# Transformer block: causal attention followed by expert-choice mixture of experts

A Trainium2 kernel in raw Bass, and a series of changes to it. Each change is traced through the code, then its result is given.

The attention part handles eight sequences of 512 tokens, and every engine walks the same list of stages from `steps()`, doing only its own share of each stage. The tensor engine writes projections, scores and transposes to PSUM banks; the scalar and vector engines empty them, gpsimd builds constants, masks and remainders, and SP moves data between HBM and SBUF. `qk` results are cut into three bfloat16 parts, written to `part_d` and read back as the stacked operands `kst` and `qst`. Tokens are picked for each of eight experts and gathered, partly during the attention part, and a second part runs both expert layers and adds the results into `acc_d`. Within each part, order between engines comes from hand-written semaphores, with rings such as `ST_RING`, `N_RING` and `PT_RING` deciding how far a producer may run ahead.

## The inputs

The reference program's inputs, by name, type and shape:

~~~text
L0_attn_x: float32 [8, 512, 256]
L0_attn_W_key: float32 [256, 256]
L0_attn_W_query: float32 [256, 256]
L0_attn_W_value: float32 [256, 256]
L0_attn_W_proj: float32 [256, 256]
L0_ffn_router_w: float32 [8, 256]
L0_ffn_w1: float32 [8, 256, 1024]
L0_ffn_b1: float32 [8, 1024]
L0_ffn_w2: float32 [8, 1024, 256]
L0_ffn_b2: float32 [8, 256]
~~~

## The kernel

This version passes the check below. Parts that the changes do not touch are left out, as marked.

~~~python
import numpy as np
import concourse.bass as bass
from concourse import mybir
from contextlib import ExitStack
F32 = mybir.dt.float32
F32R = mybir.dt.float32r
BF16 = mybir.dt.bfloat16
I32 = mybir.dt.int32
U32 = mybir.dt.uint32
ALU = mybir.AluOpType
ACT = mybir.ActivationFunctionType
AX = mybir.AxisListType
P = 128
B, T, C = 8, 512, 256
H, D = 16, 16
E, HID = 8, 1024
CAP = int(T * 2.0 / E) + 1
KC = C // P
TT = T // P
KH = HID // P
PAIRS = H // 2
GROUPS = H // 4
VW = 32
BIG_NEG = -1.0e30
EPS = 1e-5
S_SCALE = float(C) ** -1 * float(D) ** -0.5
O_SCALE = float(C) ** -0.5 * float(C) ** -0.5
K_PARTS = (0, 0, 1, 1, 0, 2)
Q_PARTS = (0, 1, 0, 1, 2, 0)
K_RUNS = ((0, 2, 0, 0), (2, 2, 1, 0), (4, 2, 0, 2))
Q_RUNS = ((0, 2, 0, 1), (2, 2, 0, 1), (4, 1, 2, 0), (5, 1, 0, 0))
KQ = len(K_PARTS) * D
KM = KQ + 3
ST_UNITS = (((0, 0, 0),), ((0, 1, 0), (0, 3, 384)), ((0, 2, 0), (1, 2, 256)), ((1, 0, 0),), ((1, 1, 0), (1, 3, 384)))
UP = len(ST_UNITS)
ST_AT = {(h, kb): (u, c) for u, unit in enumerate(ST_UNITS) for h, kb, c in unit}
N_UNITS = [u for h0 in (0, H // 2) for u in
           [(3, h0 + h, 1) for h in range(8)] + [(2, h0 + h, 1) for h in range(8)] +
           [(1, h0 + h, 2) for h in range(0, 8, 2)] + [(0, h0 + h, 4) for h in range(0, 8, 4)]]
NU = len(N_UNITS)
N_QUARTER = NU // 4
ST_RING, N_RING, PT_RING = 2, 3, 4
STAGES = (
    (0, 0, "res", 0, 0), (0, 0, "stack", 1, 1), (0, 2, "qk", 2, 0), (0, 6, "qk", 2, 1), (0, 8, "onorm", -1, 2),
    (1, 1, "onorm", -1, 3), (1, 3, "ot", -1, 0), (1, 4, "ot", -1, 1), (1, 6, "qk", 2, 2), (1, 8, "proj", -1, 0),
    (1, 9, "proj", -1, 1),
    (2, 0, "stack", 2, 0), (2, 1, "onorm", 0, 0), (2, 2, "qk", 2, 3), (2, 4, "v", 2, 0), (2, 6, "x1", -1, 0),
    (2, 7, "v", 2, 1), (2, 9, "x1t", -1, 0),
    (3, 0, "nmcut", 1, 0), (3, 1, "onorm", 0, 1), (3, 2, "nm", 1, 0), (3, 3, "x1t", -1, 1), (3, 5, "logit", -1, 0), (3, 7, "split", 3, 0),
    (3, 9, "score", -1, 0),
)
EARLY = 6
ROUNDS = -(-CAP // 8)
ROUND_AT = [(B - 1, 2 + 3 * n) for n in range(13)] + [(B, n) for n in (1, 9, 12, 14)]
STARTED = [(-2, stage, n) for stage in ("qk", "v", "stack") for n in range(4)]
AV_PLACES = (4, 5, 6, 7)
BY_ACT = ("qk", "v", "nm", "ot", "x1t")
BY_DVE = ("onorm", "proj", "logit", "pick", "picked")
def steps():
    for i in range(-3, B + 1):
        for g in range(4):
            nat_b, nat_0 = (i + 2, 0) if g == 3 else (i + 1, (g + 1) * N_QUARTER)
            for k in range(10):
                if 0 <= i < B:
                    yield "st", i, (2 * g) * UP + k
                if 0 <= nat_b < B:
                    for n in range(N_QUARTER * k // 10, N_QUARTER * (k + 1) // 10):
                        yield "nat", nat_b, nat_0 + n
                group = i * GROUPS + g - 1
                if k in AV_PLACES and 0 <= group < B * GROUPS:
                    yield "av", group, AV_PLACES.index(k)
                if (i, g, k) == (-2, 0, 0):
                    for stage, n in (("qk", 0), ("qk", 1), ("stack", 0), ("v", 0), ("qk", 2), ("qk", 3), ("v", 1)):
                        yield stage, 0, n
                for gg, kk, stage, ahead, n in STAGES:
                    if (gg, kk) == (g, k) and 0 <= i + ahead < B and (i, stage, n) not in STARTED:
                        yield stage, i + ahead, n
                place = 10 * g + k
                if (i, place) == (B - 1, 1):
                    yield "pick", 0, 0
                if (i, place) in ROUND_AT:
                    yield "round", 0, ROUND_AT.index((i, place))
                if (i, place) == (B, 16):
                    yield "picked", 0, 0
                    yield "fetch", 0, 0
def numbers(stages):
    return {x: n for n, x in enumerate(x for x in steps() if x[0] in stages)}
def pick_round(nc, link, pool, best, at, r):
    src, eight = pool[r % 2], slice(8 * r, 8 * r + 8)
    link(nc.vector.max(best[:, eight], src[:, :]))
    link(nc.vector.max_index(at[:, eight], best[:, eight], src[:, :]))
    if r + 1 < ROUNDS:
        link(nc.vector.match_replace(pool[(r + 1) % 2][:, :], best[:, eight], src[:, :], -1.0))
def attention(nc, ctx, xt_d, x_d, wqkv_d, wp_d, rw_d, x1_d, acc_d, ident, scores, chosen, w1_d, w2_d, ahead):
    def sb(name, shape, dt):
        return ctx.enter_context(nc.sbuf_tensor(name, shape, dt))
    def pb(name, shape, dt=F32):
        return ctx.enter_context(nc.psum_tensor(name, shape, dt))
    def sem(name):
        return ctx.enter_context(nc.semaphore(name))
# ... lines 101 to 181 left out
    scored = sem("scored")
    best_ready = sem("best_ready")
    left_in = sem("left_in")
    bases = sem("bases")
    part_d = nc.dram_tensor("part_d", [2, 2, 3, D, H, T], BF16).ap()
    act_no, dve_no = numbers(BY_ACT), numbers(BY_DVE)
    def act_banks(stage, b):
        return ST_RING if stage in ("qk", "v") and b == 0 else 1
    def act_bank(stage, b, n):
        return st_ps[act_no[(stage, b, n)] % ST_RING] if act_banks(stage, b) > 1 else act_ps
    block = ctx.enter_context(nc.Block())
    @block.sync
    def _(sp):
        def load_xt(b):
            sp.dma_start(xt[:, :, :], xt_d[:, b * T:(b + 1) * T].rearrange("(k p) n -> p k n", p=P)).then_inc(xt_in, 16)
        sp.dma_start(pt[:, 0, 0:3, :], wqkv_d.rearrange("(k p) n -> p k n", p=P)).then_inc(w_in, 16)
        load_xt(0)
        sp.dma_start(wp[:, :, :], wp_d.rearrange("(k p) n -> p k n", p=P)).then_inc(wp_in, 16)
        sp.dma_start(rw[:, :, :], rw_d.rearrange("(k p) n -> p k n", p=P)).then_inc(wp_in, 16)
        for stage, b, n in steps():
            if stage == "split" and b + 1 < B:
                sp.wait_ge(x_split, b + 1)
                load_xt(b + 1)
            elif stage == "res":
                if b >= 2:
                    sp.wait_ge(x1_out, 32 * (b - 1))
                    sp.wait_ge(act_ready, act_no[("x1t", b - 2, 1)] + 1)
                sp.dma_start(res[:, b % 2, :, :], x_d[b * T:(b + 1) * T, :].rearrange("(t p) n -> p t n", p=P)).then_inc(res_in[b % 2], 16)
            elif stage == "qk":
                tile, which, half_ = 4 * b + n, n % 2, n // 2
                sp.wait_ge(qk_first, tile + 1)
                sp.wait_ge(qk_rest, tile + 1)
                if b >= 2:
                    sp.wait_ge(stack_in[half_][b % 2], 16 * (len(K_RUNS) + len(Q_RUNS)) * (b // 2))
                for part in range(3):
                    dst = part_d[which, b % 2, part, :, 8 * half_:8 * half_ + 8, :]
                    sp.dma_start(dst.rearrange("d h n -> h d n"), parts[:, tile % 2, part, :]).then_inc(parts_out[tile % 2], 16)
            elif stage == "stack":
                for parity in range(2):
                    sp.wait_ge(parts_out[parity], 48 * (2 * b + n + 1))
                if b >= 2:
                    sp.wait_ge(st_done, ((b - 2) * PAIRS + 4 * (n + 1)) * UP)
                for which, stack, runs in ((0, qst, Q_RUNS), (1, kst, K_RUNS)):
                    for at, count, first, step in runs:
# ... lines 226 to 228 left out
                        sp.dma_start(stack[at * D:(at + count) * D, b % 2, 8 * n:8 * n + 8, :],
                                     src.rearrange("i d h n -> i d (h n)")).then_inc(stack_in[n][b % 2], 16)
                if (b, n) == (B - 1, 1):
                    sp.wait_ge(x_split, B)
                    sp.wait_ge(qk_rest, 4 * B)
                    sp.dma_start(ahead["w1_raw"][:, :, :], w1_d[0].rearrange("(k p) n -> p k n", p=P)).then_inc(ahead["w1_in"], 16)
                    sp.dma_start(ahead["w2_raw"][:, :, :], w2_d[0].rearrange("(k p) n -> p k n", p=P)).then_inc(ahead["w2_in"], 16)
            elif stage == "nm":
                sp.wait_ge(act_free, act_no[(stage, b, n)] + 1)
                for at in range(3):
                    sp.dma_start(qst[KQ + at:KQ + at + 1, b % 2, :, :], nmt[at * H:(at + 1) * H, :]).then_inc(rows_in, 16)
            elif stage == "picked":
                sp.wait_ge(best_ready, 1)
# ... lines 242 to 248 left out
        sp.wait_ge(left_in, 32)
        sp.wait_ge(ahead["w1_in"], 16)
        sp.wait_ge(ahead["w2_in"], 16)
    @block.gpsimd
    def _(pool):
        made = [0]
        def link(ins):
            made[0] += 1
            ins.then_inc(pool_step, 1)
            pool.wait_ge(pool_step, made[0])
        link(nc.gpsimd.memset(ident[:, :], 0.0))
        link(nc.gpsimd.affine_select(out=ident[:, :], in_=ident[:, :], compare_op=ALU.not_equal, fill=1.0, base=0,
                                     pattern=[[-1, P]], channel_multiplier=1))
        nc.gpsimd.tensor_copy(ident_b[:, :], ident[:, :]).then_inc(consts, 1)
        link(nc.gpsimd.memset(tri[:, :, :], 0.0))
        nc.gpsimd.affine_select(out=tri[:, :, :], in_=tri[:, :, :], compare_op=ALU.is_ge, fill=BIG_NEG, base=0,
                                pattern=[[0, 4], [-1, P]], channel_multiplier=1).then_inc(consts, 1)
        link(nc.gpsimd.memset(half[:, :], -0.5))
        nc.gpsimd.iota(base_i[:, :], pattern=[[T, EARLY]], base=0, channel_multiplier=0).then_inc(bases, 1)
        for stage, b, n in steps():
            if stage == "st":
                pool.wait_ge(exp_done, (b * PAIRS * UP) + n + 1)
                pair, u = n // UP, n % UP
                tiles = [c // P for _, _, c in ST_UNITS[u]]
                x = pt[:, (b * PAIRS + pair) % PT_RING, u, :].rearrange("p (j q) -> p j q", q=P)
                x = x[:, tiles[0]:tiles[-1] + 1:max(1, tiles[-1] - tiles[0]), :]
                nc.gpsimd.affine_select(out=x, in_=x, compare_op=ALU.is_ge, fill=0.0, base=0,
                                        pattern=[[0, len(tiles)], [1, P]], channel_multiplier=-1).then_inc(masked, 1)
            elif stage == "qk" and b:
                tile = 4 * b + n
                pool.wait_ge(qk_first, tile + 1)
                pool.wait_ge(act_free, act_no[(stage, b, n)] + 1)
                pool.wait_ge(qk_rest, tile)
                pool.wait_ge(parts_out[tile % 2], 48 * (tile // 2))
                link(nc.gpsimd.tensor_tensor(qk_r[:, :], qk_f[:, tile % 2, :], parts[:, tile % 2, 0, :], ALU.subtract))
                link(nc.gpsimd.tensor_tensor(parts[:, tile % 2, 1, :], qk_f[:, tile % 2, :], parts[:, tile % 2, 0, :], ALU.subtract))
                nc.gpsimd.tensor_tensor(parts[:, tile % 2, 2, :], qk_r[:, :], parts[:, tile % 2, 1, :], ALU.subtract).then_inc(qk_rest, 1)
            elif stage == "split":
                pool.wait_ge(x_hi, b + 1)
                nc.gpsimd.tensor_tensor(xt_lo[:, :, :], xt[:, :, :], xt_hi[:, :, :].bitcast(F32), ALU.subtract).then_inc(x_split, 1)
                if b == 0:
                    link(nc.gpsimd.memset(vaug[:, :, :, :, D:VW], 0.0))
                    nc.gpsimd.memset(vaug[:, :, :, :, D:D + 1], 1.0).then_inc(consts, 1)
                    pool.wait_ge(consts, 3)
                    two_ones = float(np.array([0x3F803F80], np.uint32).view(np.float32)[0])
                    nc.gpsimd.memset(kst[KQ:KM, :, :, :].rearrange("p a h n -> p (a h n)").bitcast(F32), two_ones).then_inc(consts, 1)
                    pool.wait_ge(consts, 4)
            elif stage == "x1":
                pool.wait_ge(var_ready, b + 1)
                nc.gpsimd.tensor_tensor(rstd[:, :], ve[:, :], half[:, :], ALU.pow).then_inc(rstd_ready, 1)
            elif stage == "fetch":
                pool.wait_ge(dve_free, dve_no[("picked", 0, 0)] + 1)
                pool.wait_ge(x1_out, 32 * EARLY)
                for q in range(2):
                    for at, j in enumerate(CHUNKS[q]):
                        nc.gpsimd.indirect_dma_start(ahead[f"tok{q}"][:, at, :], None, x1_d[0:EARLY * T, :],
                                                     bass.IndirectOffsetOnAxis(ap=chosen["tok_no"][:, j, 0:1], axis=0)).then_inc(ahead[f"tok_in{q}"], 16)
    @block.scalar
    def _(act):
        for stage, b, n in steps():
            if stage in BY_ACT:
                act.wait_ge(act_ready, act_no[(stage, b, n)] + 1)
            if stage == "st":
                at, slot = b * PAIRS * UP + n, b * PAIRS + n // UP
                act.wait_ge(st_done, at + 1)
                if n % UP == 0 and slot >= PT_RING:
                    act.wait_ge(av_done, (slot - PT_RING) // 2 + 1)
                nc.scalar.activation(pt[:, slot % PT_RING, n % UP, :], st_ps[at % ST_RING][:, :], ACT.Exp,
                                     scale=S_SCALE).then_inc(exp_done, 1)
            elif stage == "split":
                act.wait_ge(xt_in, 16 * (b + 1))
                if b >= 1:
                    act.wait_ge(act_ready, act_no[("v", b - 1, 1)] + 1)
                    act.wait_ge(x_split, b)
                nc.scalar.activation(xt_hi[:, :, :], xt[:, :, :], ACT.Copy).then_inc(x_hi, 1)
            elif stage == "av" and n == 3:
                act.wait_ge(av_done, b + 1)
                if b >= 2:
                    last = ("onorm", (b - 2) // GROUPS, (b - 2) % GROUPS)
                    act.wait_ge(dve_ready, dve_no[last] + 1)
                nc.scalar.activation(av_sb[:, b % 2, :], av_ps[:, :], ACT.Copy).then_inc(av_out, 1)
            elif stage == "qk":
                tile = 4 * b + n
                if tile >= 2:
                    act.wait_ge(qk_rest, tile - 1)
                    act.wait_ge(parts_out[tile % 2], 48 * (tile // 2))
                bank = act_bank(stage, b, n)
                nc.scalar.activation(parts[:, tile % 2, 0, :], bank[:, :], ACT.Copy).then_inc(qk_first, 1)
                nc.scalar.activation(qk_f[:, tile % 2, :], bank[:, :], ACT.Copy).then_inc(act_free, 1)
            elif stage == "v":
                if b == 0 and n == 0:
                    act.wait_ge(consts, 3)
                if b >= 3:
                    act.wait_ge(av_done, (b - 2) * GROUPS)
                src = act_bank(stage, b, n)[:, :].rearrange("p (t h d) -> p t h d", t=2, h=H)
                for t in range(2):
                    ins = nc.scalar.activation(vaug[:, b % 3, 2 * n + t, :, 0:D], src[:, t, :, :], ACT.Copy)
                ins.then_inc(act_free, 1)
            elif stage == "nm":
                if b >= 1:
                    act.wait_ge(rows_in, 48 * b)
                nc.scalar.activation(nmt[:, :], nm_ps[0:3 * H, 0:T], ACT.Copy).then_inc(act_free, 1)
            elif stage == "ot":
                if b >= 1:
                    act.wait_ge(dve_ready, dve_no[("proj", b - 1, 1)] + 1)
                nc.scalar.activation(o_t[:, n, :], act_ps[:, :], ACT.Copy).then_inc(act_free, 1)
            elif stage == "x1t":
                if b >= 1:
                    act.wait_ge(dve_ready, dve_no[("logit", b - 1, 0)] + 1)
                nc.scalar.activation(x1t[:, n, :], act_ps[:, :], ACT.Copy).then_inc(act_free, 1)
            elif stage == "logit":
                act.wait_ge(dve_free, dve_no[(stage, b, n)] + 1)
                if b >= 1:
                    act.wait_ge(scored, b)
                nc.scalar.activation(lge[:, :, :], lg[:, :, :], ACT.Exp).then_inc(lexp, 1)
    @block.vector
    def _(dve):
        made = [0]
        def link(ins):
            made[0] += 1
            ins.then_inc(dve_step, 1)
            dve.wait_ge(dve_step, made[0])
        dve.wait_ge(w_in, 16)
        raw = pt[:, 0, 0:3, :].rearrange("p a n -> p (a n)").rearrange("p (k n) -> p k n", k=KC)
        link(nc.vector.tensor_copy(w_hi[:, :, :], raw))
        nc.vector.tensor_tensor(w_lo[:, :, :], raw, w_hi[:, :, :].bitcast(F32), ALU.subtract).then_inc(w_split, 1)
        for stage, b, n in steps():
            if stage in BY_DVE:
                dve.wait_ge(dve_ready, dve_no[(stage, b, n)] + 1)
            if stage == "nat":
                qb, h0, heads = N_UNITS[n]
                at = b * NU + n
                dve.wait_ge(nat_done, at + 1)
                src = n_ps[at % N_RING][:, 0:heads * (qb + 1) * P].rearrange("p (h k) -> p h k", h=heads)
                nc.vector.tensor_reduce(out=nmax[:, b % 2, qb, h0:h0 + heads], in_=src, axis=AX.X, op=ALU.max, negate=True).then_inc(max_done, 1)
            elif stage == "qk" and b == 0:
                dve.wait_ge(qk_first, n + 1)
                dve.wait_ge(act_free, act_no[(stage, b, n)] + 1)
                if n:
                    dve.wait_ge(qk_rest, n)
                if n >= 2:
                    dve.wait_ge(parts_out[n % 2], 48 * (n // 2))
                link(nc.vector.tensor_tensor(qk_r[:, :], qk_f[:, n % 2, :], parts[:, n % 2, 0, :], ALU.subtract))
                link(nc.vector.tensor_tensor(parts[:, n % 2, 1, :], qk_f[:, n % 2, :], parts[:, n % 2, 0, :], ALU.subtract))
                nc.vector.tensor_tensor(parts[:, n % 2, 2, :], qk_r[:, :], parts[:, n % 2, 1, :], ALU.subtract).then_inc(qk_rest, 1)
            elif stage == "nmcut":
                dve.wait_ge(max_done, NU * (b + 1))
                if b >= 1:
                    dve.wait_ge(act_ready, act_no[("nm", b - 1, 0)] + 1)
                link(nc.vector.tensor_copy(nm3[:, :, 0, :], nmax[:, b % 2, :, :]))
                link(nc.vector.tensor_tensor(nmax_r[:, :, :], nmax[:, b % 2, :, :], nm3[:, :, 0, :], ALU.subtract))
                link(nc.vector.tensor_copy(nm3[:, :, 1, :], nmax_r[:, :, :]))
                nc.vector.tensor_tensor(nm3[:, :, 2, :], nmax_r[:, :, :], nm3[:, :, 1, :], ALU.subtract).then_inc(nm_parts, 1)
            elif stage == "onorm":
                src = dve_ps[:, :].rearrange("p (t j v) -> p t j v", t=TT, j=4)
                link(nc.vector.reciprocal(rden[:, :, :], src[:, :, :, D]))
                if b >= 1 and n == 0:
                    dve.wait_ge(act_ready, act_no[("ot", b - 1, 1)] + 1)
                dst = o_nat[:, :, 4 * D * n:4 * D * (n + 1)].rearrange("p t (j d) -> p t j d", j=4)
                nc.vector.tensor_tensor(dst, src[:, :, :, 0:D], rden[:, :, :].unsqueeze(3).to_broadcast([P, TT, 4, D]), ALU.mult).then_inc(dve_free, 1)
            elif stage == "proj":
                if n == 0:
# ... lines 411 to 429 left out
            elif stage == "x1":
                dve.wait_ge(rstd_ready, b + 1)
                for t in range(TT):
                    row = res[:, b % 2, t, :]
                    nc.vector.tensor_scalar(row, row, mv[:, t, 0:1], rstd[:, t:t + 1], ALU.subtract, ALU.mult).then_inc(x1_ready, 1)
            elif stage == "logit":
                src = dve_ps[:, 0:TT * E].rearrange("p (t e) -> p t e", t=TT)
                link(nc.vector.tensor_reduce(out=lmax[:, :], in_=src, axis=AX.X, op=ALU.max))
                if b >= 1:
                    dve.wait_ge(lexp, b)
                nc.vector.tensor_tensor(lg[:, :, :], src, lmax[:, :].unsqueeze(2).to_broadcast([P, TT, E]), ALU.subtract).then_inc(dve_free, 1)
            elif stage == "pick":
                nc.vector.tensor_copy(row_pool[0][:, :], dve_ps[0:early, :]).then_inc(dve_free, 1)
# ... lines 443 to 447 left out
            elif stage == "picked":
                dve.wait_ge(bases, 1)
                src = dve_ps[:, 0:2 * early].rearrange("p (a b e) -> p a b e", a=2, b=EARLY)
                link(nc.vector.tensor_tensor(chosen["tok_no"][:, 0:EARLY, :], src[:, 0, :, :],
                                             base_i[:, :].unsqueeze(2).to_broadcast([P, EARLY, E]), ALU.add))
                nc.vector.tensor_copy(chosen["gate"][:, 0:EARLY, :], src[:, 1, :, :]).then_inc(dve_free, 1)
            elif stage == "score":
                dve.wait_ge(lexp, b + 1)
                link(nc.vector.tensor_reduce(out=lsum[:, :], in_=lge[:, :, :], axis=AX.X, op=ALU.add))
                link(nc.vector.reciprocal(linv[:, :], lsum[:, :]))
                nc.vector.tensor_tensor(scores[:, :, b, :], lge[:, :, :], linv[:, :].unsqueeze(2).to_broadcast([P, TT, E]), ALU.mult).then_inc(scored, 1)
    @block.tensor
    def _(pe):
        pe.wait_ge(w_split, 1)
        for stage, b, n in steps():
            if stage in BY_ACT and act_no[(stage, b, n)] >= act_banks(stage, b):
                pe.wait_ge(act_free, act_no[(stage, b, n)] - act_banks(stage, b) + 1)
            if stage in BY_DVE and dve_no[(stage, b, n)]:
                pe.wait_ge(dve_free, dve_no[(stage, b, n)])
            if stage == "st":
                at = b * PAIRS * UP + n
                pair, u = n // UP, n % UP
                if b == 0 and n == 0:
                    pe.wait_ge(consts, 4)
                if n == 0:
                    pe.wait_ge(rows_in, 48 * (b + 1))
                if at >= ST_RING:
                    pe.wait_ge(exp_done, at - ST_RING + 1)
                for hh, kb, c in ST_UNITS[u]:
                    h = 2 * pair + hh
                    ins = nc.tensor.matmul(st_ps[at % ST_RING][:, c:c + T - kb * P], kst[0:KM, b % 2, h, kb * P:(kb + 1) * P],
                                           qst[0:KM, b % 2, h, kb * P:T], start=True, stop=True)
                ins.then_inc(st_done, 1)
            elif stage == "nat":
                qb, h0, heads = N_UNITS[n]
                at = b * NU + n
                if b == 0 and n == 0:
                    pe.wait_ge(consts, 2)
                if n % (NU // 2) == 0:
                    pe.wait_ge(stack_in[n // (NU // 2)][b % 2], 16 * (len(K_RUNS) + len(Q_RUNS)) * (b // 2 + 1))
                if at >= N_RING:
                    pe.wait_ge(max_done, at - N_RING + 1)
                bank, w = n_ps[at % N_RING], (qb + 1) * P
                if qb == 0:
# ... lines 492 to 500 left out
            elif stage == "av":
                seq, group = b // GROUPS, b % GROUPS
                if n == 0:
# ... lines 504 to 506 left out
                    if group == 0:
                        pe.wait_ge(act_free, act_no[("v", seq, 1)] + 1)
                for j in range(4):
                    h = 4 * group + j
# ... lines 511 to 522 left out
            elif stage == "qk":
                which, half_ = n % 2, n // 2
                pe.wait_ge(x_split, b + 1)
                cols = slice(which * C + half_ * P, which * C + half_ * P + P)
                for at, (w, x) in enumerate(((w_hi, xt_hi), (w_hi, xt_lo), (w_lo, xt_hi))):
                    for k in range(KC):
                        ins = nc.tensor.matmul(act_bank(stage, b, n)[:, :], w[:, k, cols], x[:, k, :], start=at + k == 0, stop=at == 2 and k == KC - 1)
                ins.then_inc(act_ready, 1)
            elif stage == "v":
                for t in range(2):
                    toks = slice((2 * n + t) * P, (2 * n + t + 1) * P)
                    for at, (w, x) in enumerate(((w_hi, xt_hi), (w_hi, xt_lo), (w_lo, xt_hi))):
                        for k in range(KC):
                            ins = nc.tensor.matmul(act_bank(stage, b, n)[:, t * C:(t + 1) * C], x[:, k, toks], w[:, k, 2 * C:3 * C],
                                                   start=at + k == 0, stop=at == 2 and k == KC - 1)
                ins.then_inc(act_ready, 1)
            elif stage == "nm":
                pe.wait_ge(nm_parts, b + 1)
                for t in range(TT):
                    ins = nc.tensor.transpose(nm_ps[0:3 * H, t * P:(t + 1) * P], nm3[:, t, :, :].rearrange("p i h -> p (i h)"), ident_b[:, :])
                ins.then_inc(act_ready, 1)
            elif stage == "ot":
                pe.wait_ge(dve_free, dve_no[("onorm", b, 3)] + 1)
                for t in range(TT):
                    ins = nc.tensor.transpose(act_ps[:, t * P:(t + 1) * P], o_nat[:, t, n * P:(n + 1) * P], ident[:, :])
                ins.then_inc(act_ready, 1)
            elif stage == "proj":
                if b == 0 and n == 0:
                    pe.wait_ge(wp_in, 32)
                pe.wait_ge(act_free, act_no[("ot", b, 1)] + 1)
                for t in range(2):
                    toks = slice((2 * n + t) * P, (2 * n + t + 1) * P)
                    for k in range(KC):
                        ins = nc.tensor.matmul(dve_ps[:, t * C:(t + 1) * C], o_t[:, k, toks], wp[:, k, :], start=k == 0, stop=k == KC - 1)
                ins.then_inc(dve_ready, 1)
# ... lines 558 to 568 left out
            elif stage == "picked":
                pe.wait_ge(best_ready, 1)
                nc.tensor.transpose(dve_ps[:, 0:early], best_f[:, 0:P], ident[0:early, 0:early])
                nc.tensor.transpose(dve_ps[:, early:2 * early], best[:, 0:P], ident[0:early, 0:early]).then_inc(dve_ready, 1)
            elif stage == "logit":
                pe.wait_ge(act_free, act_no[("x1t", b, 1)] + 1)
                for t in range(TT):
                    for k in range(KC):
# ... lines 577 to 579 left out
LEFT = B
CHUNKS = ((0, 1, 2), (3, 4, 5), (6, 7, LEFT))
NC = len(CHUNKS)
LATE = B - EARLY
JOBS = [(0, 0), (0, 1), (1, 0), (1, 1), (0, 2), (1, 2)] + [(e, c) for e in range(2, E - 1) for c in range(NC)]
JOBS += [(E - 1, c) for c in (2, 0, 1)]
NQ = len(JOBS)
H_RING, Y_RING, TOK_RING, G_RING = 3, 2, 3, 3
TURN_AT, FETCH_AT = 6, 7
PICKED_AT = (2, 1)
ROUNDS_IN = (5, 6, 6)
DOWN_AT = (2, 5, 8)
def rows_of(tile):
    return B if tile == LEFT else P
def job(q):
    e, c = JOBS[q]
    return e, CHUNKS[c], sum(rows_of(j) for j in CHUNKS[c])
FIRST_JOB = {e: min(q for q in range(NQ) if JOBS[q][0] == e) for e in range(E)}
LAST_JOB = {e: max(q for q in range(NQ) if JOBS[q][0] == e) for e in range(E)}
FINISH = [((NQ - 2, 0), "load", 6), ((NQ - 2, 1), "load", 7), ((NQ - 2, 4), "norm", 6), ((NQ - 2, 7), "norm", 7),
# ... lines 600 to 602 left out
FIN_NO = {b: n for n, b in enumerate(b for _, stage, b in FINISH if stage == "load")}
FIN_RING = 4
def cut_at(stage, e):
    if stage == "cut1":
        return FIRST_JOB[e] - 2, 1
    return max(FIRST_JOB[e] - 2, LAST_JOB[e - 2] + 1 if e >= 2 else 0), 4
# ... lines 609 to 648 left out
ADDS = adds_before()
def experts(nc, ctx, x1_d, acc_d, w1_d, b1_d, w2_d, b2_d, out_d, ident, scores, chosen, ahead):
    def sb(name, shape, dt):
        return ctx.enter_context(nc.sbuf_tensor(name, shape, dt))
    def sem(name):
        return ctx.enter_context(nc.semaphore(name))
# ... lines 655 to 685 left out
    h_ps = [ctx.enter_context(nc.psum_tensor(f"h_ps{n}", [P, T], F32)) for n in range(H_RING)]
    y_ps = [ctx.enter_context(nc.psum_tensor(f"y_ps{n}", [P, T], F32)) for n in range(Y_RING)]
    tp_ps = [ctx.enter_context(nc.psum_tensor(f"tp_ps{n}", [P, T], F32)) for n in range(KC)]
    pick_ps = ctx.enter_context(nc.psum_tensor("pick_ps", [P, T], F32))
# ... lines 690 to 718 left out
    def _(sp):
        def load_w1(e):
            sp.wait_ge(w1_cut, e)
            sp.dma_start(w1_raw[:, :, :], w1_d[e].rearrange("(k p) n -> p k n", p=P)).then_inc(w1_in, 16)
        def load_w2(e):
            sp.wait_ge(w2_cut, e)
            sp.dma_start(w2_raw[:, :, :], w2_d[e].rearrange("(k p) n -> p k n", p=P)).then_inc(w2_in, 16)
        sp.dma_start(b1[:, :, :], b1_d.rearrange("p (e m) -> p e m", e=E)).then_inc(bias_in, 16)
        sp.dma_start(b2[:, :, :], b2_d.rearrange("e c -> (e c)").rearrange("(o n) -> o n", o=1).to_broadcast([P, E * C])).then_inc(bias_in, 16)
        for stage, q, n in expert_steps():
            if stage == "cut1" and q + 1 < E:
                load_w1(q + 1)
            elif stage == "cut2" and q + 1 < E:
                load_w2(q + 1)
            elif stage == "load":
                at = FIN_NO[q]
                sp.wait_ge(added[q], 16 * E)
                sp.wait_ge(added[LEFT], 16 * E)
                if at >= FIN_RING:
                    sp.wait_ge(fin_out[at % FIN_RING], 16 * (at // FIN_RING))
                sp.dma_start(fin[:, at % FIN_RING, :, :], acc_d[q * T:(q + 1) * T, :].rearrange("(t p) n -> p t n", p=P)).then_inc(fin_in[at % FIN_RING], 16)
            elif stage == "picked":
                sp.wait_ge(best_ready, 1)
                sp.dma_start(left_f[EARLY:B, :], best_f[:, P:P + 1]).then_inc(left_in, 16)
                sp.dma_start(left_gate[EARLY:B, :], best[:, P:P + 1]).then_inc(left_in, 16)
        for n in range(FIN_RING):
            sp.wait_ge(fin_out[n], 16 * B // FIN_RING)
    @block.gpsimd
    def _(pool):
        def choice(e, j):
            return left_no[:, e:e + 1] if j == LEFT else tok_no[:, j, e:e + 1]
        def gather(q):
            e, tiles, _ = job(q)
            if q >= TOK_RING:
                pool.wait_ge(tp_done, KC * (q - TOK_RING + 1))
            if LEFT in tiles:
                pool.wait_ge(picked, 2)
            for at, j in enumerate(tiles):
                nc.gpsimd.indirect_dma_start(tok[q % TOK_RING][0:rows_of(j), at, :], None, x1_d[:, :],
                                             bass.IndirectOffsetOnAxis(ap=choice(e, j), axis=0)).then_inc(tok_in[q % TOK_RING], 16)
        nc.gpsimd.iota(base_i[:, :, :], pattern=[[T, LATE], [0, E]], base=EARLY * T, channel_multiplier=0).then_inc(bases, 1)
        nc.gpsimd.iota(lbase_i[:, :], pattern=[[0, E]], base=0, channel_multiplier=T).then_inc(bases, 1)
        nc.gpsimd.memset(half2[:, :], -0.5).then_inc(bases, 1)
        gather(2)
        for stage, q, n in expert_steps():
            if stage == "fetch":
                gather(q)
            elif stage in ("cut1", "cut2") and q:
                raw, hi, lo, top, done = ((w1_raw, w1_hi, w1_lo, w1_top, w1_cut) if stage == "cut1" else
                                          (w2_raw, w2_hi, w2_lo, w2_top, w2_cut))
                pool.wait_ge(top, q + 1)
                nc.gpsimd.tensor_tensor(lo[:, q % 2, :, :], raw[:, :, :], hi[:, q % 2, :, :].bitcast(F32), ALU.subtract).then_inc(done, 1)
            elif stage == "down":
                e, tiles, _ = job(q)
                j = tiles[n]
                pool.wait_ge(y_ready, 3 * q + n + 1)
                for other, count in ADDS[q, j].items():
                    if count:
                        pool.wait_ge(added[other], 16 * count)
                nc.gpsimd.indirect_dma_start(acc_d[:, :], bass.IndirectOffsetOnAxis(ap=choice(e, j), axis=0),
                                             y[0:rows_of(j), j, :], None, compute_op=ALU.add).then_inc(added[j], 16)
            elif stage == "norm":
                at = FIN_NO[q]
                pool.wait_ge(bases, 3)
                pool.wait_ge(fin_var, 2 * (at + 1))
                if at >= FIN_RING:
                    pool.wait_ge(fin_done, TT * (at - FIN_RING + 1))
                nc.gpsimd.tensor_tensor(rstd2[:, at % FIN_RING, :], ve2[:, at % FIN_RING, :], half2[:, :], ALU.pow).then_inc(fin_rstd, 1)
                pool.wait_ge(fin_rstd, 2 * at + 1)
                nc.gpsimd.tensor_tensor(shift2[:, at % FIN_RING, :], nmean[:, at % FIN_RING, :], rstd2[:, at % FIN_RING, :], ALU.mult).then_inc(fin_rstd, 1)
    @block.scalar
    def _(act):
        for stage, q, n in expert_steps():
            if stage == "turn":
                _, _, cols = job(q)
                for k in range(KC):
                    act.wait_ge(tp_done, KC * q + k + 1)
                    if q >= TOK_RING:
                        act.wait_ge(h_done, KH * (q - TOK_RING + 1))
                    nc.scalar.activation(tt_hi[:, q % TOK_RING, k, 0:cols], tp_ps[k][:, 0:cols], ACT.Copy).then_inc(tp_hi, 1)
            elif stage == "up":
                e, _, cols = job(q)
                at = KH * q + n
                if at == 0:
                    act.wait_ge(bias_in, 32)
                act.wait_ge(h_done, at + 1)
                if at >= G_RING:
                    act.wait_ge(g_lo, at - G_RING + 1)
                nc.scalar.activation(g[:, at % G_RING, 0:cols], h_ps[at % H_RING][:, 0:cols], ACT.Gelu,
                                     bias=b1[:, e, n:n + 1]).then_inc(g_done, 1)
                if q >= 2 and n == 0:
                    act.wait_ge(y_done, 3 * (q - 1))
                act.wait_ge(g_done, at + 1)
                nc.scalar.activation(h_hi[:, q % 2, n, 0:cols], g[:, at % G_RING, 0:cols], ACT.Copy).then_inc(g_hi, 1)
            elif stage in ("cut1", "cut2"):
                raw, hi, came, done = (w1_raw, w1_hi, w1_in, w1_top) if stage == "cut1" else (w2_raw, w2_hi, w2_in, w2_top)
                if q >= 2 and stage == "cut1":
                    act.wait_ge(h_done, KH * (LAST_JOB[q - 2] + 1))
                elif q >= 2:
                    act.wait_ge(y_done, 3 * (LAST_JOB[q - 2] + 1))
                act.wait_ge(came, 16 * (q + 1))
                nc.scalar.activation(hi[:, q % 2, :, :], raw[:, :, :], ACT.Copy).then_inc(done, 1)
        for b, at in FIN_NO.items():
            act.wait_ge(fin_rstd, 2 * (at + 1))
            for t in range(TT):
                row = fin[:, at % FIN_RING, t, :]
                nc.scalar.activation(row, row, ACT.Identity, bias=shift2[:, at % FIN_RING, t:t + 1],
                                     scale=rstd2[:, at % FIN_RING, t:t + 1]).then_inc(fin_done, 1)
            act.wait_ge(fin_done, TT * (at + 1))
            act.dma_start(out_d[b * T:(b + 1) * T, :].rearrange("(t p) n -> p t n", p=P), fin[:, at % FIN_RING, :, :]).then_inc(fin_out[at % FIN_RING], 16)
# ... lines 829 to 831 left out
        def link(ins):
            made[0] += 1
            ins.then_inc(dve_step2, 1)
            dve.wait_ge(dve_step2, made[0])
# ... lines 836 to 898 left out
    def _(pe):
        for stage, q, n in expert_steps():
            e, tiles, cols = job(q) if stage in ("turn", "up", "down") else (0, (), 0)
            if stage == "turn":
                pe.wait_ge(tok_in[q % TOK_RING], 48 * (q // TOK_RING + 1))
                for k in range(KC):
                    if q:
                        pe.wait_ge(tp_lo, KC * (q - 1) + k + 1)
                    for at, j in enumerate(tiles):
                        rows = rows_of(j)
                        ins = nc.tensor.transpose(tp_ps[k][:, at * P:at * P + rows], tok[q % TOK_RING][0:rows, at, k * P:(k + 1) * P],
                                                  ident[0:rows, 0:rows])
                    ins.then_inc(tp_done, 1)
            elif stage == "rows":
                for t in range(TT):
                    ins = nc.tensor.transpose(pick_ps[0:late, t * P:(t + 1) * P], scores[:, t, EARLY:B, :].rearrange("p b e -> p (b e)"),
                                              ident[:, :])
                ins.then_inc(rows_ready, 1)
            elif stage == "picked":
                pe.wait_ge(best_ready, 1)
                nc.tensor.transpose(pick_ps[:, 0:late], best_f[:, 0:P], ident[0:late, 0:late])
                nc.tensor.transpose(pick_ps[:, late:2 * late], best[:, 0:P], ident[0:late, 0:late]).then_inc(best_t, 1)
            elif stage == "up":
                at = KH * q + n
                if n == 0:
                    pe.wait_ge(tp_hi, KC * (q + 1))
                    pe.wait_ge(tp_lo, KC * (q + 1))
                    pe.wait_ge(w1_cut, e + 1)
                if at >= H_RING:
                    pe.wait_ge(g_done, at - H_RING + 1)
                units = slice(n * P, (n + 1) * P)
                terms = [(w, x, k) for w, x in ((w1_hi, tt_hi), (w1_hi, tt_lo), (w1_lo, tt_hi)) for k in range(KC)]
                for i, (w, x, k) in enumerate(terms):
                    ins = nc.tensor.matmul(h_ps[at % H_RING][:, 0:cols], w[:, e % 2, k, units], x[:, q % TOK_RING, k, 0:cols],
                                           start=i == 0, stop=i == len(terms) - 1)
                ins.then_inc(h_done, 1)
            elif stage == "down":
                at, rows = 3 * q + n, rows_of(tiles[n])
                if n == 0:
                    pe.wait_ge(g_hi, KH * (q + 1))
                    pe.wait_ge(g_lo, KH * (q + 1))
                    pe.wait_ge(w2_cut, e + 1)
                if at >= Y_RING:
                    pe.wait_ge(y_out, at - Y_RING + 1)
                toks = slice(n * P, n * P + rows)
                terms = [(x, w, m) for m in range(KH) for x, w in ((h_hi, w2_hi), (h_lo, w2_hi), (h_hi, w2_lo))]
                for i, (x, w, m) in enumerate(terms):
                    ins = nc.tensor.matmul(y_ps[at % Y_RING][0:rows, 0:C], x[:, q % 2, m, toks], w[:, e % 2, m, :],
                                           start=i == 0, stop=i == len(terms) - 1)
                ins.then_inc(y_done, 1)
def build(nc, xt_d, x_d, wqkv_d, wp_d, rw_d, w1_d, b1_d, w2_d, b2_d, out_d):
    x1_d = nc.dram_tensor("x1", [B * T, C], F32).ap()
    acc_d = nc.dram_tensor("acc", [B * T, C], F32).ap()
    with ExitStack() as both:
        def sb(name, shape, dt):
            return both.enter_context(nc.sbuf_tensor(name, shape, dt))
# ... lines 955 to 962 left out
        ahead = {
# ... lines 964 to 967 left out
            "w1_in": both.enter_context(nc.semaphore("w1_in")),
            "w2_in": both.enter_context(nc.semaphore("w2_in")),
            "tok_in0": both.enter_context(nc.semaphore("tok_in0")),
            "tok_in1": both.enter_context(nc.semaphore("tok_in1")),
# ... lines 972 to 976 left out
def kernel(L0_attn_x, L0_attn_W_key, L0_attn_W_query, L0_attn_W_value, L0_attn_W_proj,
# ... lines 978 to 995 left out
    args = [nc.dram_tensor(n, a.shape, mybir.dt.from_np(a.dtype), kind="ExternalInput").ap() for n, a in arrays.items()]
    out = nc.dram_tensor("out_0", (B * T, C), F32, kind="ExternalOutput").ap()
# ... lines 998 to 1001 left out
~~~

## The check

Each version is built for the chip and then run in the instruction-level simulator with its race detector on. The run must end, and the outputs must be finite and agree with the reference within bounds. A version can fail by a data race (a PSUM bank conflict among them), a semaphore race, a deadlock, NaN or inf, wrong values, a read of memory that it has not written, or a refusal by the build. The simulator fills memory that was never written with NaN and refuses most reads of bytes that still belong to an earlier tile.

## Change 1, to the kernel above

~~~diff
--- before.py
+++ after.py
@@ -264,6 +264,11 @@
         nc.gpsimd.affine_select(out=tri[:, :, :], in_=tri[:, :, :], compare_op=ALU.is_ge, fill=BIG_NEG, base=0,
                                 pattern=[[0, 4], [-1, P]], channel_multiplier=1).then_inc(consts, 1)
         link(nc.gpsimd.memset(half[:, :], -0.5))
+        two_ones = float(np.array([0x3F803F80], np.uint32).view(np.float32)[0])
+        nc.gpsimd.memset(kst[KQ:KM, :, :, :].rearrange("p a h n -> p (a h n)").bitcast(F32), two_ones).then_inc(consts, 1)
+        pool.wait_ge(consts, 3)
+        link(nc.gpsimd.memset(vaug[:, :, :, :, D:VW], 0.0))
+        nc.gpsimd.memset(vaug[:, :, :, :, D:D + 1], 1.0).then_inc(consts, 1)
         nc.gpsimd.iota(base_i[:, :], pattern=[[T, EARLY]], base=0, channel_multiplier=0).then_inc(bases, 1)
         for stage, b, n in steps():
             if stage == "st":
@@ -274,7 +279,7 @@
                 x = x[:, tiles[0]:tiles[-1] + 1:max(1, tiles[-1] - tiles[0]), :]
                 nc.gpsimd.affine_select(out=x, in_=x, compare_op=ALU.is_ge, fill=0.0, base=0,
                                         pattern=[[0, len(tiles)], [1, P]], channel_multiplier=-1).then_inc(masked, 1)
-            elif stage == "qk" and b:
+            elif stage == "qk":
                 tile = 4 * b + n
                 pool.wait_ge(qk_first, tile + 1)
                 pool.wait_ge(act_free, act_no[(stage, b, n)] + 1)
~~~

The change adds early gpsimd memsets of `kst[KQ:KM]` and `vaug` ahead of the step loop, and lets the gpsimd `qk` branch run for `b == 0` too. Two things are to be checked: whether each `consts` threshold stands for the memsets its waiter needs, and whether `qk_r`, `parts` and `qk_rest` get exactly one ordered set of updates per tile.

Before the loop `consts` now counts `ident_b` 1, `tri` 2, `kst` 3 and the ones memset of `vaug` 4. The `split` branch for `b == 0` keeps its own memsets, which add 5 and 6. So `act.wait_ge(consts, 3)` now stands for `kst`, and gpsimd's waits at 3 and 4 inside `split` can pass before the repeated memsets in front of them finish.

The early ones memset writes `vaug[:, :, :, :, D:D + 1]` and signals only `consts`. gpsimd then waits for `x_hi` at 1, which the scalar engine raises after `xt_in` alone, and issues `link(nc.gpsimd.memset(vaug[:, :, :, :, D:VW], 0.0))` over the same column. No wait for `consts` at 4 stands between, so two writes of `vaug` are unordered: a data race. Another ones memset follows the linked zeros, so every order leaves 1.0 there; the race rule is what breaks.

`qk` holds a second fault: the vector branch remains, so both engines write `qk_r` and `parts`, and four tiles raise `qk_rest` to 8. It comes later, since `split` 0 is yielded at `i == -3` and those tiles at `i == -2`.

Verdict: it fails with a data race.

Result: the version failed with a data race.

~~~text
RaceCondition: Single-core race (core 0)
WRITE(vaug) without proper synchronization with prior op WRITE(vaug) which is Pool instruction #14, but this WRITE is only synchronized with Pool instructions through #13.
Prior Instruction I-517 :  PL Memset wait:S[pool_step]>=5 out=[dt.float32@vaug_set+16:[[6144, 128], [32, 192]]] mode=Const constant=1065353216  update:S[consts]++1
Current Instruction I-521 :  PL Memset out=[dt.float32@vaug_set+16:[[6144, 128], [32, 192], [1, 16]]] mode=Const constant=0  update:S[pool_step]++1
~~~

## Change 2, to the kernel above

~~~diff
--- before.py
+++ after.py
@@ -39,7 +39,7 @@
            [(1, h0 + h, 2) for h in range(0, 8, 2)] + [(0, h0 + h, 4) for h in range(0, 8, 4)]]
 NU = len(N_UNITS)
 N_QUARTER = NU // 4
-ST_RING, N_RING, PT_RING = 2, 3, 4
+ST_RING, N_RING, PT_RING = 3, 2, 4
 STAGES = (
     (0, 0, "res", 0, 0), (0, 0, "stack", 1, 1), (0, 2, "qk", 2, 0), (0, 6, "qk", 2, 1), (0, 8, "onorm", -1, 2),
     (1, 1, "onorm", -1, 3), (1, 3, "ot", -1, 0), (1, 4, "ot", -1, 1), (1, 6, "qk", 2, 2), (1, 8, "proj", -1, 0),
@@ -52,7 +52,6 @@
 EARLY = 6
 ROUNDS = -(-CAP // 8)
 ROUND_AT = [(B - 1, 2 + 3 * n) for n in range(13)] + [(B, n) for n in (1, 9, 12, 14)]
-STARTED = [(-2, stage, n) for stage in ("qk", "v", "stack") for n in range(4)]
 AV_PLACES = (4, 5, 6, 7)
 BY_ACT = ("qk", "v", "nm", "ot", "x1t")
 BY_DVE = ("onorm", "proj", "logit", "pick", "picked")
@@ -73,7 +72,7 @@
                     for stage, n in (("qk", 0), ("qk", 1), ("stack", 0), ("v", 0), ("qk", 2), ("qk", 3), ("v", 1)):
                         yield stage, 0, n
                 for gg, kk, stage, ahead, n in STAGES:
-                    if (gg, kk) == (g, k) and 0 <= i + ahead < B and (i, stage, n) not in STARTED:
+                    if (gg, kk) == (g, k) and 0 <= i + ahead < B and not (i == -2 and i + ahead == 0):
                         yield stage, i + ahead, n
                 place = 10 * g + k
                 if (i, place) == (B - 1, 1):
@@ -264,6 +263,11 @@
         nc.gpsimd.affine_select(out=tri[:, :, :], in_=tri[:, :, :], compare_op=ALU.is_ge, fill=BIG_NEG, base=0,
                                 pattern=[[0, 4], [-1, P]], channel_multiplier=1).then_inc(consts, 1)
         link(nc.gpsimd.memset(half[:, :], -0.5))
+        two_ones = float(np.array([0x3F803F80], np.uint32).view(np.float32)[0])
+        nc.gpsimd.memset(kst[KQ:KM, :, :, :].rearrange("p a h n -> p (a h n)").bitcast(F32), two_ones).then_inc(consts, 1)
+        pool.wait_ge(consts, 3)
+        link(nc.gpsimd.memset(vaug[:, :, :, :, D:VW], 0.0))
+        nc.gpsimd.memset(vaug[:, :, :, :, D:D + 1], 1.0).then_inc(consts, 1)
         nc.gpsimd.iota(base_i[:, :], pattern=[[T, EARLY]], base=0, channel_multiplier=0).then_inc(bases, 1)
         for stage, b, n in steps():
             if stage == "st":
@@ -274,25 +278,20 @@
                 x = x[:, tiles[0]:tiles[-1] + 1:max(1, tiles[-1] - tiles[0]), :]
                 nc.gpsimd.affine_select(out=x, in_=x, compare_op=ALU.is_ge, fill=0.0, base=0,
                                         pattern=[[0, len(tiles)], [1, P]], channel_multiplier=-1).then_inc(masked, 1)
-            elif stage == "qk" and b:
+            elif stage == "qk":
                 tile = 4 * b + n
                 pool.wait_ge(qk_first, tile + 1)
                 pool.wait_ge(act_free, act_no[(stage, b, n)] + 1)
-                pool.wait_ge(qk_rest, tile)
-                pool.wait_ge(parts_out[tile % 2], 48 * (tile // 2))
+                if tile:
+                    pool.wait_ge(qk_rest, tile)
+                if tile >= 2:
+                    pool.wait_ge(parts_out[tile % 2], 48 * (tile // 2))
                 link(nc.gpsimd.tensor_tensor(qk_r[:, :], qk_f[:, tile % 2, :], parts[:, tile % 2, 0, :], ALU.subtract))
                 link(nc.gpsimd.tensor_tensor(parts[:, tile % 2, 1, :], qk_f[:, tile % 2, :], parts[:, tile % 2, 0, :], ALU.subtract))
                 nc.gpsimd.tensor_tensor(parts[:, tile % 2, 2, :], qk_r[:, :], parts[:, tile % 2, 1, :], ALU.subtract).then_inc(qk_rest, 1)
             elif stage == "split":
                 pool.wait_ge(x_hi, b + 1)
                 nc.gpsimd.tensor_tensor(xt_lo[:, :, :], xt[:, :, :], xt_hi[:, :, :].bitcast(F32), ALU.subtract).then_inc(x_split, 1)
-                if b == 0:
-                    link(nc.gpsimd.memset(vaug[:, :, :, :, D:VW], 0.0))
-                    nc.gpsimd.memset(vaug[:, :, :, :, D:D + 1], 1.0).then_inc(consts, 1)
-                    pool.wait_ge(consts, 3)
-                    two_ones = float(np.array([0x3F803F80], np.uint32).view(np.float32)[0])
-                    nc.gpsimd.memset(kst[KQ:KM, :, :, :].rearrange("p a h n -> p (a h n)").bitcast(F32), two_ones).then_inc(consts, 1)
-                    pool.wait_ge(consts, 4)
             elif stage == "x1":
                 pool.wait_ge(var_ready, b + 1)
                 nc.gpsimd.tensor_tensor(rstd[:, :], ve[:, :], half[:, :], ALU.pow).then_inc(rstd_ready, 1)
@@ -337,7 +336,7 @@
                 nc.scalar.activation(qk_f[:, tile % 2, :], bank[:, :], ACT.Copy).then_inc(act_free, 1)
             elif stage == "v":
                 if b == 0 and n == 0:
-                    act.wait_ge(consts, 3)
+                    act.wait_ge(consts, 4)
                 if b >= 3:
                     act.wait_ge(av_done, (b - 2) * GROUPS)
                 src = act_bank(stage, b, n)[:, :].rearrange("p (t h d) -> p t h d", t=2, h=H)
@@ -381,16 +380,6 @@
                 dve.wait_ge(nat_done, at + 1)
                 src = n_ps[at % N_RING][:, 0:heads * (qb + 1) * P].rearrange("p (h k) -> p h k", h=heads)
                 nc.vector.tensor_reduce(out=nmax[:, b % 2, qb, h0:h0 + heads], in_=src, axis=AX.X, op=ALU.max, negate=True).then_inc(max_done, 1)
-            elif stage == "qk" and b == 0:
-                dve.wait_ge(qk_first, n + 1)
-                dve.wait_ge(act_free, act_no[(stage, b, n)] + 1)
-                if n:
-                    dve.wait_ge(qk_rest, n)
-                if n >= 2:
-                    dve.wait_ge(parts_out[n % 2], 48 * (n // 2))
-                link(nc.vector.tensor_tensor(qk_r[:, :], qk_f[:, n % 2, :], parts[:, n % 2, 0, :], ALU.subtract))
-                link(nc.vector.tensor_tensor(parts[:, n % 2, 1, :], qk_f[:, n % 2, :], parts[:, n % 2, 0, :], ALU.subtract))
-                nc.vector.tensor_tensor(parts[:, n % 2, 2, :], qk_r[:, :], parts[:, n % 2, 1, :], ALU.subtract).then_inc(qk_rest, 1)
             elif stage == "nmcut":
                 dve.wait_ge(max_done, NU * (b + 1))
                 if b >= 1:
@@ -468,7 +457,7 @@
                 at = b * PAIRS * UP + n
                 pair, u = n // UP, n % UP
                 if b == 0 and n == 0:
-                    pe.wait_ge(consts, 4)
+                    pe.wait_ge(consts, 3)
                 if n == 0:
                     pe.wait_ge(rows_in, 48 * (b + 1))
                 if at >= ST_RING:
~~~

The change sets `ST_RING` to 3 and `N_RING` to 2, rewrites the `STARTED` filter, moves the `kst` and `vaug` memsets ahead of the loop, and gives gpsimd every `qk` remainder. Two things are to be checked: whether the renumbered `consts` waits cover the memsets their engines depend on, and whether gpsimd, in its step order, serves the `b == 0` tiles without a circular wait.

`consts` now counts `ident_b`, `tri`, `kst[KQ:KM]` and, behind `pool.wait_ge(consts, 3)`, the ones memset of `vaug`, whose zeros are linked before it. Four increments exist, so `act.wait_ge(consts, 4)` before the first `v` covers `vaug`. The tensor engine's 3 before `st` means the first three, because the fourth is issued only once 3 is reached. Its 2 before `nat` has further backing: `v` (0, 1), number 5 over three banks, needs `act_free` at 3, and the scalar engine issues only two such increments before its wait at 4.

gpsimd's setup waits on no other engine; then come `split` 0 and tiles 0 to 3. The vector branch is gone, so `qk_rest` rises once per tile, and the wait for `qk_rest` at `tile` orders the reuse of `qk_r`. Tile 2 needs `act_free` at 4 and `parts_out[0]` at 48. Those 48 are SP's three DMAs of tile 0, sent after `qk_rest` 1, and the scalar copy of tile 2 asks for the same two counts. Tile 3 does likewise with slot 1 and `qk_rest` 2. Each of these waits points at an earlier step or at earlier work on the same tile, so no circle closes. The ring sizes enter bank indices and reuse waits by name, and the new filter drops at `i == -2` the entries with ahead 2, the seven that the list at (-2, 0, 0) yields.

Verdict: it passes the check.

Result: the version passed the check.

## Change 3, on top of change 2

~~~diff
--- before.py
+++ after.py
@@ -68,11 +68,8 @@
                 group = i * GROUPS + g - 1
                 if k in AV_PLACES and 0 <= group < B * GROUPS:
                     yield "av", group, AV_PLACES.index(k)
-                if (i, g, k) == (-2, 0, 0):
-                    for stage, n in (("qk", 0), ("qk", 1), ("stack", 0), ("v", 0), ("qk", 2), ("qk", 3), ("v", 1)):
-                        yield stage, 0, n
                 for gg, kk, stage, ahead, n in STAGES:
-                    if (gg, kk) == (g, k) and 0 <= i + ahead < B and not (i == -2 and i + ahead == 0):
+                    if (gg, kk) == (g, k) and 0 <= i + ahead < B:
                         yield stage, i + ahead, n
                 place = 10 * g + k
                 if (i, place) == (B - 1, 1):
@@ -184,19 +181,15 @@
     bases = sem("bases")
     part_d = nc.dram_tensor("part_d", [2, 2, 3, D, H, T], BF16).ap()
     act_no, dve_no = numbers(BY_ACT), numbers(BY_DVE)
-    def act_banks(stage, b):
-        return ST_RING if stage in ("qk", "v") and b == 0 else 1
-    def act_bank(stage, b, n):
-        return st_ps[act_no[(stage, b, n)] % ST_RING] if act_banks(stage, b) > 1 else act_ps
     block = ctx.enter_context(nc.Block())
     @block.sync
     def _(sp):
         def load_xt(b):
             sp.dma_start(xt[:, :, :], xt_d[:, b * T:(b + 1) * T].rearrange("(k p) n -> p k n", p=P)).then_inc(xt_in, 16)
+        load_xt(0)
         sp.dma_start(pt[:, 0, 0:3, :], wqkv_d.rearrange("(k p) n -> p k n", p=P)).then_inc(w_in, 16)
-        load_xt(0)
-        sp.dma_start(wp[:, :, :], wp_d.rearrange("(k p) n -> p k n", p=P)).then_inc(wp_in, 16)
-        sp.dma_start(rw[:, :, :], rw_d.rearrange("(k p) n -> p k n", p=P)).then_inc(wp_in, 16)
+        sp.dma_start(wp[:, :, :], wp_d.rearrange("(k p) n -> p k n", p=P)).then_inc(w_in, 16)
+        sp.dma_start(rw[:, :, :], rw_d.rearrange("(k p) n -> p k n", p=P)).then_inc(w_in, 16)
         for stage, b, n in steps():
             if stage == "split" and b + 1 < B:
                 sp.wait_ge(x_split, b + 1)
@@ -331,15 +324,14 @@
                 if tile >= 2:
                     act.wait_ge(qk_rest, tile - 1)
                     act.wait_ge(parts_out[tile % 2], 48 * (tile // 2))
-                bank = act_bank(stage, b, n)
-                nc.scalar.activation(parts[:, tile % 2, 0, :], bank[:, :], ACT.Copy).then_inc(qk_first, 1)
-                nc.scalar.activation(qk_f[:, tile % 2, :], bank[:, :], ACT.Copy).then_inc(act_free, 1)
+                nc.scalar.activation(parts[:, tile % 2, 0, :], act_ps[:, :], ACT.Copy).then_inc(qk_first, 1)
+                nc.scalar.activation(qk_f[:, tile % 2, :], act_ps[:, :], ACT.Copy).then_inc(act_free, 1)
             elif stage == "v":
                 if b == 0 and n == 0:
                     act.wait_ge(consts, 4)
                 if b >= 3:
                     act.wait_ge(av_done, (b - 2) * GROUPS)
-                src = act_bank(stage, b, n)[:, :].rearrange("p (t h d) -> p t h d", t=2, h=H)
+                src = act_ps[:, :].rearrange("p (t h d) -> p t h d", t=2, h=H)
                 for t in range(2):
                     ins = nc.scalar.activation(vaug[:, b % 3, 2 * n + t, :, 0:D], src[:, t, :, :], ACT.Copy)
                 ins.then_inc(act_free, 1)
@@ -367,7 +359,7 @@
             made[0] += 1
             ins.then_inc(dve_step, 1)
             dve.wait_ge(dve_step, made[0])
-        dve.wait_ge(w_in, 16)
+        dve.wait_ge(w_in, 48)
         raw = pt[:, 0, 0:3, :].rearrange("p a n -> p (a n)").rearrange("p (k n) -> p k n", k=KC)
         link(nc.vector.tensor_copy(w_hi[:, :, :], raw))
         nc.vector.tensor_tensor(w_lo[:, :, :], raw, w_hi[:, :, :].bitcast(F32), ALU.subtract).then_inc(w_split, 1)
@@ -447,17 +439,17 @@
                 nc.vector.tensor_tensor(scores[:, :, b, :], lge[:, :, :], linv[:, :].unsqueeze(2).to_broadcast([P, TT, E]), ALU.mult).then_inc(scored, 1)
     @block.tensor
     def _(pe):
+        pe.wait_ge(consts, 4)
+        pe.wait_ge(w_in, 48)
         pe.wait_ge(w_split, 1)
         for stage, b, n in steps():
-            if stage in BY_ACT and act_no[(stage, b, n)] >= act_banks(stage, b):
-                pe.wait_ge(act_free, act_no[(stage, b, n)] - act_banks(stage, b) + 1)
+            if stage in BY_ACT and act_no[(stage, b, n)]:
+                pe.wait_ge(act_free, act_no[(stage, b, n)])
             if stage in BY_DVE and dve_no[(stage, b, n)]:
                 pe.wait_ge(dve_free, dve_no[(stage, b, n)])
             if stage == "st":
                 at = b * PAIRS * UP + n
                 pair, u = n // UP, n % UP
-                if b == 0 and n == 0:
-                    pe.wait_ge(consts, 3)
                 if n == 0:
                     pe.wait_ge(rows_in, 48 * (b + 1))
                 if at >= ST_RING:
@@ -470,8 +462,6 @@
             elif stage == "nat":
                 qb, h0, heads = N_UNITS[n]
                 at = b * NU + n
-                if b == 0 and n == 0:
-                    pe.wait_ge(consts, 2)
                 if n % (NU // 2) == 0:
                     pe.wait_ge(stack_in[n // (NU // 2)][b % 2], 16 * (len(K_RUNS) + len(Q_RUNS)) * (b // 2 + 1))
                 if at >= N_RING:
@@ -515,14 +505,14 @@
                 cols = slice(which * C + half_ * P, which * C + half_ * P + P)
                 for at, (w, x) in enumerate(((w_hi, xt_hi), (w_hi, xt_lo), (w_lo, xt_hi))):
                     for k in range(KC):
-                        ins = nc.tensor.matmul(act_bank(stage, b, n)[:, :], w[:, k, cols], x[:, k, :], start=at + k == 0, stop=at == 2 and k == KC - 1)
+                        ins = nc.tensor.matmul(act_ps[:, :], w[:, k, cols], x[:, k, :], start=at + k == 0, stop=at == 2 and k == KC - 1)
                 ins.then_inc(act_ready, 1)
             elif stage == "v":
                 for t in range(2):
                     toks = slice((2 * n + t) * P, (2 * n + t + 1) * P)
                     for at, (w, x) in enumerate(((w_hi, xt_hi), (w_hi, xt_lo), (w_lo, xt_hi))):
                         for k in range(KC):
-                            ins = nc.tensor.matmul(act_bank(stage, b, n)[:, t * C:(t + 1) * C], x[:, k, toks], w[:, k, 2 * C:3 * C],
+                            ins = nc.tensor.matmul(act_ps[:, t * C:(t + 1) * C], x[:, k, toks], w[:, k, 2 * C:3 * C],
                                                    start=at + k == 0, stop=at == 2 and k == KC - 1)
                 ins.then_inc(act_ready, 1)
             elif stage == "nm":
@@ -536,8 +526,6 @@
                     ins = nc.tensor.transpose(act_ps[:, t * P:(t + 1) * P], o_nat[:, t, n * P:(n + 1) * P], ident[:, :])
                 ins.then_inc(act_ready, 1)
             elif stage == "proj":
-                if b == 0 and n == 0:
-                    pe.wait_ge(wp_in, 32)
                 pe.wait_ge(act_free, act_no[("ot", b, 1)] + 1)
                 for t in range(2):
                     toks = slice((2 * n + t) * P, (2 * n + t + 1) * P)
~~~

The change drops the prologue for sequence 0, sends all `qk` and `v` results through `act_ps`, counts three weight loads on `w_in`, and moves the tensor engine's `consts` waits to its start. Two things are to be checked: whether sequence 0's `qk`, `v` and `stack` steps each occur once, before their consumers, and whether `w_in` at 48 covers every read of `pt`, `wp` and `rw`.

At `i == -2` the `STAGES` entries with ahead 2 now yield sequence 0: `qk` 0 and 1 at `g == 0`, `qk` 2 at `g == 1`, then `stack` 0, `qk` 3, `v` 0 and `v` 1 at `g == 2`. `stack` 1 has ahead 1 and comes at `i == -1`, place (0, 0). The first `nat` is at `g == 3`; `nat` 22, the first on `stack_in[1]`, is at `g == 1` of `i == -1`; `st` and `av` start at `i == 0`. The six results take numbers 0 to 5 through `act_ps`, and each after the first waits for `act_free` at its own number, so the bank is emptied in between.

`w_in` gets 16 from each of three loads, and 48 needs all of them. The vector engine waits for 48 before reading `raw`, and the tensor engine before its first step, so its later reads of `wp` and `rw` are covered. Slot 0 of `pt` is overwritten first by the exponential of `st` 0, after `st_done`; that matmul follows `w_split`, raised behind both reads of `raw`. The opening wait for `consts` at 4 rests on gpsimd's setup alone.

Verdict: it passes the check.

Result: the version passed the check.

## Change 4, to the kernel above

~~~diff
--- before.py
+++ after.py
@@ -39,7 +39,7 @@
            [(1, h0 + h, 2) for h in range(0, 8, 2)] + [(0, h0 + h, 4) for h in range(0, 8, 4)]]
 NU = len(N_UNITS)
 N_QUARTER = NU // 4
-ST_RING, N_RING, PT_RING = 2, 3, 4
+ST_RING, N_RING, PT_RING = 3, 2, 4
 STAGES = (
     (0, 0, "res", 0, 0), (0, 0, "stack", 1, 1), (0, 2, "qk", 2, 0), (0, 6, "qk", 2, 1), (0, 8, "onorm", -1, 2),
     (1, 1, "onorm", -1, 3), (1, 3, "ot", -1, 0), (1, 4, "ot", -1, 1), (1, 6, "qk", 2, 2), (1, 8, "proj", -1, 0),
@@ -52,7 +52,6 @@
 EARLY = 6
 ROUNDS = -(-CAP // 8)
 ROUND_AT = [(B - 1, 2 + 3 * n) for n in range(13)] + [(B, n) for n in (1, 9, 12, 14)]
-STARTED = [(-2, stage, n) for stage in ("qk", "v", "stack") for n in range(4)]
 AV_PLACES = (4, 5, 6, 7)
 BY_ACT = ("qk", "v", "nm", "ot", "x1t")
 BY_DVE = ("onorm", "proj", "logit", "pick", "picked")
@@ -73,7 +72,7 @@
                     for stage, n in (("qk", 0), ("qk", 1), ("stack", 0), ("v", 0), ("qk", 2), ("qk", 3), ("v", 1)):
                         yield stage, 0, n
                 for gg, kk, stage, ahead, n in STAGES:
-                    if (gg, kk) == (g, k) and 0 <= i + ahead < B and (i, stage, n) not in STARTED:
+                    if (gg, kk) == (g, k) and 0 <= i + ahead < B and not (i == -2 and i + ahead == 0):
                         yield stage, i + ahead, n
                 place = 10 * g + k
                 if (i, place) == (B - 1, 1):
@@ -194,10 +193,10 @@
     def _(sp):
         def load_xt(b):
             sp.dma_start(xt[:, :, :], xt_d[:, b * T:(b + 1) * T].rearrange("(k p) n -> p k n", p=P)).then_inc(xt_in, 16)
+        load_xt(0)
         sp.dma_start(pt[:, 0, 0:3, :], wqkv_d.rearrange("(k p) n -> p k n", p=P)).then_inc(w_in, 16)
-        load_xt(0)
-        sp.dma_start(wp[:, :, :], wp_d.rearrange("(k p) n -> p k n", p=P)).then_inc(wp_in, 16)
-        sp.dma_start(rw[:, :, :], rw_d.rearrange("(k p) n -> p k n", p=P)).then_inc(wp_in, 16)
+        sp.dma_start(wp[:, :, :], wp_d.rearrange("(k p) n -> p k n", p=P)).then_inc(w_in, 16)
+        sp.dma_start(rw[:, :, :], rw_d.rearrange("(k p) n -> p k n", p=P)).then_inc(w_in, 16)
         for stage, b, n in steps():
             if stage == "split" and b + 1 < B:
                 sp.wait_ge(x_split, b + 1)
@@ -264,6 +263,11 @@
         nc.gpsimd.affine_select(out=tri[:, :, :], in_=tri[:, :, :], compare_op=ALU.is_ge, fill=BIG_NEG, base=0,
                                 pattern=[[0, 4], [-1, P]], channel_multiplier=1).then_inc(consts, 1)
         link(nc.gpsimd.memset(half[:, :], -0.5))
+        two_ones = float(np.array([0x3F803F80], np.uint32).view(np.float32)[0])
+        nc.gpsimd.memset(kst[KQ:KM, :, :, :].rearrange("p a h n -> p (a h n)").bitcast(F32), two_ones).then_inc(consts, 1)
+        pool.wait_ge(consts, 3)
+        link(nc.gpsimd.memset(vaug[:, :, :, :, D:VW], 0.0))
+        nc.gpsimd.memset(vaug[:, :, :, :, D:D + 1], 1.0).then_inc(consts, 1)
         nc.gpsimd.iota(base_i[:, :], pattern=[[T, EARLY]], base=0, channel_multiplier=0).then_inc(bases, 1)
         for stage, b, n in steps():
             if stage == "st":
~~~

The change swaps the `ST_RING` and `N_RING` sizes, rewrites the `STARTED` filter, loads `xt` first, moves the `wp` and `rw` loads onto `w_in`, and adds early `kst` and `vaug` memsets. Two things are to be checked: whether each `w_in` and `wp_in` wait can be met, and only by the loads it guards, and whether each `consts` threshold stands for the memsets its waiter needs.

Three loads now add 16 each to `w_in`: `pt`, `wp` and `rw`. The vector engine still opens with `dve.wait_ge(w_in, 16)` and then reads `raw`, a view of `pt[:, 0, 0:3, :]`. SP issues the three with no wait between them. The Trainium skill's page "DMA: Bandwidth & Descriptors" states that a DMA's 16 come from engines finishing independently, and that two DMAs in flight on one semaphore can fill each other's count. Ten from `pt` and six from `wp` make 16 with part of `pt` missing. A load that the wait does not guard can meet it: a semaphore race, with wrong weights on a chip.

Two faults lie behind it. Both increments of `wp_in` were moved away, so `pe.wait_ge(wp_in, 32)` before `proj`, at `i == 1`, goes unmet. `consts` reaches 4 early while `split` 0 repeats the memsets, so its zeros of `vaug` overlap the early ones with no wait between. The vector wait opens its block, while gpsimd's repeat stands behind the whole setup and `x_hi`.

Verdict: it fails with a semaphore race.

Result: the version failed with a semaphore race.

~~~text
SemaphoreRace: DVE (I-2651) waits for semaphore $104 w_in >= 16, which can be met by SP (I-53) (incremented it to 16) and also by SP (I-55) (incremented it to 48): on hardware the wait may pass after either.
~~~

## Change 5, to the kernel above

~~~diff
--- before.py
+++ after.py
@@ -467,8 +467,6 @@
             if stage == "st":
                 at = b * PAIRS * UP + n
                 pair, u = n // UP, n % UP
-                if b == 0 and n == 0:
-                    pe.wait_ge(consts, 4)
                 if n == 0:
                     pe.wait_ge(rows_in, 48 * (b + 1))
                 if at >= ST_RING:
@@ -481,8 +479,6 @@
             elif stage == "nat":
                 qb, h0, heads = N_UNITS[n]
                 at = b * NU + n
-                if b == 0 and n == 0:
-                    pe.wait_ge(consts, 2)
                 if n % (NU // 2) == 0:
                     pe.wait_ge(stack_in[n // (NU // 2)][b % 2], 16 * (len(K_RUNS) + len(Q_RUNS)) * (b // 2 + 1))
                 if at >= N_RING:
~~~

The change removes the tensor engine's wait for `consts` at 4 before the first `st` unit and at 2 before the first `nat` unit. Two things are to be checked: whether another chain of waits orders the memset of `kst[KQ:KM]` before the first `st` matmul, and whether another orders the writes of `ident_b` and `tri` before the first `nat` unit.

gpsimd writes `kst[KQ:KM]` in `split` 0 as the fourth `consts` increment and then stops at `pool.wait_ge(consts, 4)`. Only four increments exist, so the memset is complete when that wait passes. gpsimd's next work is `split` 1, whose subtract takes `x_split` from 1 to 2. The tensor engine's `qk` branch runs `pe.wait_ge(x_split, b + 1)`, which is 2 at `qk` (1, 0), yielded at `i == -1`. The first `st` is yielded at `i == 0`, so its read of `kst[0:KM]` follows the memset.

`ident_b` and `tri` are the first two increments, and the ones memset of `vaug` is the third. A count of 3 means all three, because the fourth is issued behind `pool.wait_ge(consts, 3)`. The scalar engine issues two `act_free` increments, for `qk` tiles 0 and 1, before `act.wait_ge(consts, 3)` at `v` (0, 0). The tensor engine reaches `v` (0, 1), number 5 over two banks, and needs `act_free` at 4, so two counted increments lie behind that wait. The first `nat` comes at `g == 3` of `i == -2`, after this `v`, and is ordered.

Verdict: it passes the check.

Result: the version passed the check.
